# A change to a kernel

A Trainium2 kernel in raw Bass. Each change is traced through the code before it is run; then its result is given, and at the end why.

## The inputs

From the reference program:

~~~python
kernel_name = 'mk_decoder_postln_d2_seqx_r8_5b4922'
~~~

The reference program's inputs, by name, type and shape:

~~~text
x: float32 [8, 128, 256]
ctx_2048: float32 [8, 128, 256]
mask_BxSxS2_ff0: float32 [8, 128, 128]
L0_attn_Wq: float32 [256, 256]
L0_attn_bq: float32 [256]
L0_attn_Wk: float32 [256, 256]
L0_attn_bk: float32 [256]
L0_attn_Wv: float32 [256, 256]
L0_attn_bv: float32 [256]
L0_attn_Wo: float32 [256, 256]
L0_attn_bo: float32 [256]
L0_attn_alibi_slopes: float32 [16]
L0_xattn_ssm_kernel: float32 [16, 256]
L0_xattn_D: float32 [16]
L0_ffn_router_w: float32 [256, 8]
L0_ffn_router_b: float32 [8]
L0_ffn_expert_w: float32 [8, 256, 256]
L0_ffn_expert_b: float32 [8, 256]
L0_ffn_out_w: float32 [256, 256]
L0_ffn_out_b: float32 [256]
L1_attn_Wq: float32 [256, 256]
L1_attn_Wk: float32 [256, 256]
L1_attn_Wv: float32 [256, 256]
L1_attn_Wo: float32 [256, 256]
L1_attn_gamma: float32 [16]
L1_attn_beta: float32 [16]
L1_xattn_wq: float32 [256, 256]
L1_xattn_bq: float32 [256]
L1_xattn_wk: float32 [256, 256]
L1_xattn_bk: float32 [256]
L1_xattn_wv: float32 [256, 256]
L1_xattn_bv: float32 [256]
L1_xattn_wo: float32 [256, 256]
L1_xattn_bo: float32 [256]
L1_ffn_w_gate: float32 [1024, 256]
L1_ffn_w_up: float32 [1024, 256]
L1_ffn_w_down: float32 [256, 1024]
~~~

## The kernel

This version passes the check below. Parts that the changes do not touch are left out, as marked.

~~~python
from contextlib import ExitStack
import concourse.bass as bass
from concourse import mybir
F32 = mybir.dt.float32
BF16 = mybir.dt.bfloat16
ALU = mybir.AluOpType
ACT = mybir.ActivationFunctionType
AX = mybir.AxisListType
B, S, D = 8, 128, 256
H, HD = 16, 16
PAD = 32
LANES, GROUPS = 4, 4
KC = D // 128
MH, MD = 16, 8
E = 8
FF = 1024
FC = FF // 128
LN_EPS = 1e-5
Q_EPS = 1e-8
ACT_EPS = 1e-5
ROUND = 1.5 * 2.0 ** 23
A, MIX, MOE, LIN, CROSS, FFN = range(6)
ATT = {A: 0, LIN: 1, CROSS: 2}
STG = {A: 0, MOE: 1, LIN: 2}
SEMAPHORES = """
x_staged xt_ps xt qk_ps v_ps q_pad k_pad v qt_ps kt_ps qt kt scores scores_read exped probs
pv pv_sb sum_ps rec o_n ot_ps ot out_ps
ln_sum ln_stats ln_mv ln_var ln_rstd x xb den hold stored const_ready pads_ready
qk_c qk_sq qk_var qk_sd qk_rstd
kv y_ps y_q mixed mix_xt_ps mix_xt mix_out_ps toep_ready
moe_xt_ps moe_xt logits gate_logits gate_max gate_shift gate_exp gate_gt gate_eq gate_tie gate_sum
gate_rank gate_top gate_total gate_rec gates h_ps gelu moe_acc moe_ot_ps moe_ot moe_out_ps
bias_parts lin_prep lin_ready cross_prep cross_ready w_int w_int_ps w_scale_ps
x_amax x_scale x_rec x_clip x_add x_int o_amax o_scale o_rec o_clip o_add o_int
ctx_free q_scaled ctx_staged masked maxed  cross_exped pt_ps pt out_scaled
ffn_abs ffn_abs_ps ffn_mean ffn_inv ffn_fac ffn_low ffn_high ffn_ready ffn_xt_ps ffn_xt up_ps silu hid_f ht_ps ht had_ps had_sb gate_ps up_kept
fly1 fly2 z_amax z_scale z_prod z_rec z_prep z_clip z_add z_int zt_ps zt ffn_out_ps x_prep
""".split()
LOADS = "x x_rest const a a_small ctx toep moe moe_small moe_bias lin cross mask ffn0 ffn1 ffn2".split()
def loop(eng, visit, first):
    with eng.Fori(first // 2, B // 2) as t:
        visit(2 * t, 0)
        visit(2 * t + 1, 1)
OPEN, REST = "open", "rest"
def join(tail, last, head, first, after=None, opens=0):
    for k in range(max(last - B + 1, first)):
        if k < opens:
            head(k, k % 2, OPEN)
        if B + k <= last:
            tail(B + k, k % 2)
        if k < opens:
            head(k, k % 2, REST)
        elif k < first:
            head(k, k % 2)
        if after is not None:
            after(k)
def at(s, skew):
    e = s - skew
    return e if not isinstance(s, int) or 0 <= e < B else None
def half_of(n, j):
    return 2 * n - 1 + j
def past(e, first):
    return not isinstance(e, int) or e >= first
def build(nc, t_in, out):
    st = ExitStack()
    with st:
        def sb(name, shape, dt=F32):
            return st.enter_context(nc.sbuf_tensor(name, shape, dt))
        def psum(name, shape, dt=F32):
            return st.enter_context(nc.psum_tensor(name, shape, dt))
        x_res = sb("x_res", [128, B, D])
        ctx_t = sb("ctx_t", [128, KC, B, S])
        mask_sb = sb("mask_sb", [128, B, S])
        ident = sb("ident", [128, 128])
        ident_h = sb("ident_h", [128, 128], BF16)
        keep = sb("keep", [128, 128])
        had = sb("had", [128, 3, 128])
        pos = sb("pos", [128, 2])
        ones = sb("ones", [128, 128])
        neghalf = sb("neghalf", [128, 2 * H])
        euler = sb("euler", [128, E])
        lower = sb("lower", [128, E, E])
        a_wqk = sb("a_wqk", [128, KC, 2 * D])
        a_wv = sb("a_wv", [128, KC, D])
# ... lines 85 to 200 left out
        g2 = psum("g2", [128, 512])
        g3 = psum("g3", [128, 512])
        m = {n: st.enter_context(nc.semaphore(n)) for n in SEMAPHORES}
        load = {n: st.enter_context(nc.semaphore("load_" + n)) for n in LOADS}
        block = st.enter_context(nc.Block())
        def entry(t, b):
            return t[:, b, :] if isinstance(b, int) else t[:, bass.ds(b, 1), :]
        def heads(ap):
            return ap.rearrange("p (h d) -> p h d", d=HD)
        def half(ap):
            return ap.bitcast(BF16)
        @block.sync
        def _(sp):
            def get(dst, name, group):
                sp.dma_start(dst, t_in[name]).then_inc(load[group], 16)
# ... lines 216 to 258 left out
        def _(pe):
            def turn(dst, src, idm, n=KC):
                for c in range(n):
                    last = pe.transpose(dst[:, c * 128:(c + 1) * 128], src[:, c * 128:(c + 1) * 128], idm[:, :])
                return last
            def product(dst, lhs_t, w):
                n = w.shape[1]
                for c in range(n):
                    last = pe.matmul(dst, lhs_t[:, c * 128:(c + 1) * 128], w[:, c, :], start=(c == 0), stop=(c == n - 1))
                return last
            def attention(layer, base, stage_base):
                cross = layer == CROSS
                idm = ident_h if cross else ident
                def weighted_sum(v, vp, halves=(0, 1)):
                    w = probs_t if cross else probs[:, vp, :]
                    pe.wait_ge(m["v"], base + (min(v + 2, B) if isinstance(v, int) else v + 2))
                    for j in halves:
                        if cross:
                            pe.wait_ge(m["pt"], half_of(v + 1, j))
                        else:
                            pe.wait_ge(m["probs"], half_of(base + v + 1, j))
                        for g in range(GROUPS):
                            for i in (2 * j, 2 * j + 1):
                                last = pe.matmul(g2[32 * i:32 * i + 32, g * S:(g + 1) * S], v_aug[:, vp, LANES * g + i, :],
                                                 w[:, i * 512 + g * S:i * 512 + (g + 1) * S], start=True, stop=True)
                    if j == 1:
                        last.then_inc(m["pv"], 1)
                def project(f, p):
                    if cross:
                        pe.wait_ge(m["ctx_staged"], f + 1)
                        ctx = ctx_s[:, p, :, :].rearrange("p c s -> p (c s)")
                        product(g1[:, D:2 * D], ctx, c_wk[:, :, :])
                        pe.wait_ge(m["xt"], base + f + 1)
                        product(g1[:, 0:D], xi_t[:, p, :], c_wint[:, 0, :, :]).then_inc(m["qk_ps"], 1)
                    else:
                        pe.wait_ge(m["xt"], base + f + 1)
                        product(g1[:, :], x_t[:, p, :], (a_wqk if layer == A else l_wqk)[:, :, :]).then_inc(m["qk_ps"], 1)
                def project_values(f, p):
                    first = isinstance(f, int) and f == 0
                    if cross:
                        if first:
                            pe.wait_ge(m["pv_sb"], base)
                        ctx = ctx_s[:, p, :, :].rearrange("p c s -> p (c s)")
                        product(g2[:, 0:D], ctx, c_wv[:, :, :]).then_inc(m["v_ps"], 1)
                    else:
                        if layer == LIN and first:
                            pe.wait_ge(m["moe_ot"], B - 1)
                        product(g2[:, 0:D], x_t[:, p, :], (a_wv if layer == A else l_wv)[:, :, :]).then_inc(m["v_ps"], 1)
                def turn_sums(z, p):
                    if layer > A or past(z, 1):
                        pe.wait_ge(m["ln_sum"], layer * B + z)
                    pe.wait_ge(m["pv_sb"], base + z + 1)
                    turn(g3, o_sum[:, p, :], ident, GROUPS).then_inc(m["sum_ps"], 1)
                def turn_heads(z, p):
                    if cross:
                        pe.wait_ge(m["o_int"], z + 1)
                        turn(half(g3[:, 0:128]), oi[:, p, :], idm).then_inc(m["ot_ps"], 1)
                    else:
                        pe.wait_ge(m["o_n"], base + z + 1)
                        turn(g3, o_n[:, p, :], idm).then_inc(m["ot_ps"], 1)
                def output(z, p):
                    pe.wait_ge(m["ot"], base + z + 1)
                    if cross:
                        product(g3[:, D:2 * D], oi_t[:, p, :], c_wint[:, 1, :, :]).then_inc(m["out_ps"], 1)
                    else:
                        product(g3[:, D:2 * D], o_t[:, p, :], (a_wo if layer == A else l_wo)[:, :, :]).then_inc(m["out_ps"], 1)
                def turn_qk(f, p):
                    n = base + f + 1
                    pe.wait_ge(m["q_pad"], n)
                    turn(g0, q_pad[:, p, :, :].rearrange("p h d -> p (h d)"), ident, GROUPS).then_inc(m["qt_ps"], 1)
                    pe.wait_ge(m["k_pad"], n)
                    turn(g1, k_pad[:, p, :, :].rearrange("p h d -> p (h d)"), ident, GROUPS).then_inc(m["kt_ps"], 1)
                def score(f, v, p):
                    n = base + f + 1
                    pe.wait_ge(m["qt"], n)
                    pe.wait_ge(m["kt"], n)
                    rows = HD + 2 if layer == A else HD
                    for j in range(2):
                        if cross and v is not None:
                            pe.wait_ge(m["pt"], half_of(v + 1, j))
                        elif cross:
                            pe.wait_ge(m["scores_read"], 4 * B)
                        elif past(f, 1):
                            pe.wait_ge(m["scores_read"], half_of(n - 1, j))
                        elif layer == LIN:
                            pe.wait_ge(m["gelu"], E // 2 * B)
                        for g in range(GROUPS):
# ... lines 346 to 351 left out
                def turn_weights(v, vp):
                    for j in range(2):
                        pe.wait_ge(m["cross_exped"], half_of(v + 1, j))
                        for i in (2 * j, 2 * j + 1):
                            last = turn(sc[:, i, :], probs[:, vp, i * 512:(i + 1) * 512], ident, GROUPS)
                        last.then_inc(m["pt_ps"], 1)
                def visit(s, p, part=None):
                    f, v, z = at(s, 0), at(s, 1), at(s, 2)
                    if f is not None and part != REST:
                        if cross:
                            pe.wait_ge(m["x_int"], f + 1)
                            turn(half(g0[:, 0:128]), xi[:, p, :], idm).then_inc(m["xt_ps"], 1)
                        else:
                            pe.wait_ge(m["x_staged"], stage_base + f + 1)
                            turn(g0, xs[:, p, :], idm).then_inc(m["xt_ps"], 1)
                    if z is not None:
                        turn_sums(z, p)
                    if f is not None and part != REST:
                        project(f, p)
                    if part == OPEN:
                        return
                    if layer == A and z is not None:
                        turn_heads(z, p)
                    if f is not None:
                        project_values(f, p)
                    if layer == LIN and z is not None:
                        turn_heads(z, p)
                    if layer == LIN and v is not None:
                        weighted_sum(v, 1 - p, (0,))
                    if z is not None and not cross:
                        output(z, p)
                    if cross and f is None and z is not None:
                        turn_heads(z, p)
                        output(z, p)
                    if f is not None:
                        turn_qk(f, p)
                    if layer == LIN and v is not None:
                        weighted_sum(v, 1 - p, (1,))
                    if layer == A and v is not None:
                        weighted_sum(v, 1 - p)
                    if cross and v is not None:
                        turn_weights(v, 1 - p)
                    if cross and f is not None and z is not None:
                        turn_heads(z, p)
                        output(z, p)
                    if f is not None:
                        score(f, v, p)
                    if cross and v is not None:
                        weighted_sum(v, 1 - p)
                return visit
            pe.wait_ge(load["const"], 48)
            pe.wait_ge(load["a"], 48)
            visit_a = attention(A, 0, 0)
            join(None, 0, visit_a, 2)
            loop(pe, visit_a, 2)
            def cross_weights():
# ... lines 408 to 420 left out
            def convolve(h):
                pe.wait_ge(m["kv"], KC * (h + 1))
                if h >= 2:
                    pe.wait_ge(m["y_q"], KC * (h - 1))
                r = h % 2
                pe.matmul(sc[:, 2 * r, :], toep[:, h, 0:128], kv[:, r, 0, :], start=True, stop=True).then_inc(m["y_ps"], 1)
                pe.matmul(sc[:, 2 * r + 1, :], toep[:, h, 128:256], kv[:, r, 0, :], start=True, stop=False)
                pe.matmul(sc[:, 2 * r + 1, :], toep[:, h, 0:128], kv[:, r, 1, :], start=False, stop=True).then_inc(m["y_ps"], 1)
            pe.wait_ge(m["toep_ready"], 2)
            pe.wait_ge(m["scores_read"], 2 * B)
            for b in range(B):
                if b == B - 1:
                    convolve(0)
                pe.wait_ge(m["x"], b + 1)
                if b >= 2:
                    pe.wait_ge(m["mix_xt"], b - 1)
                turn((g0, g1)[b % 2], x_res[:, b, :], ident).then_inc(m["mix_xt_ps"], 1)
            convolve(1)
            pe.wait_ge(m["mix_xt"], B)
            cross_weights()
            for h in range(2, MH):
                convolve(h)
            pe.wait_ge(m["mixed"], KC * MH)
            for b in range(B):
                if b >= 2:
                    pe.wait_ge(m["ln_sum"], MIX * B + b - 1)
                for c in range(KC):
                    last = pe.transpose((g2, g3)[b % 2][:, c * 128:(c + 1) * 128], o_all[:, c, b, :], ident[:, :])
                last.then_inc(m["mix_out_ps"], 1)
            def visit_moe(s, p):
                f, z = at(s, 0), at(s, 2)
                if f is not None:
                    pe.wait_ge(m["x_staged"], STG[MOE] * B + f + 1)
                    turn(g0, xs[:, p, :], ident).then_inc(m["moe_xt_ps"], 1)
                if z is not None:
                    pe.wait_ge(m["moe_acc"], E * z + E)
                    if isinstance(z, int) and z == B - 1:
                        pe.wait_ge(m["v"], B + 1)
                    turn(g2, o_n[:, p, :], ident).then_inc(m["moe_ot_ps"], 1)
                if f is not None:
                    pe.wait_ge(m["moe_xt"], f + 1)
                    product(g1[:, 0:E], x_t[:, p, :], router_w[:, :, :]).then_inc(m["logits"], 1)
                    for q in range(E // 2):
                        if past(f, 1):
                            pe.wait_ge(m["gelu"], 4 * f - 3 + q)
                        cols = slice(2 * q * D, 2 * (q + 1) * D)
                        pe.matmul(sc[:, q, :], row_sel_h[:, q, :], moe_b3[:, :], start=True, stop=False)
                        for c in range(KC):
                            last = pe.matmul(sc[:, q, :], x_t[:, p, c * S:(c + 1) * S], moe_w[:, c, cols],
                                             start=False, stop=(c == KC - 1))
                        last.then_inc(m["h_ps"], 1)
                        if q == 0 and z is not None:
                            moe_out(z, p)
                else:
                    moe_out(z, p)
            def moe_out(z, p):
                if past(z, 1):
                    pe.wait_ge(m["ln_sum"], MOE * B + z)
                pe.wait_ge(m["moe_ot"], z + 1)
                product(g3[:, 0:D], o_t[:, p, :], out_w[:, :, :]).then_inc(m["moe_out_ps"], 1)
            pe.wait_ge(m["bias_parts"], 6)
            pe.wait_ge(m["cross_ready"], 2)
            pe.wait_ge(load["moe"], 32)
            pe.wait_ge(load["moe_small"], 64)
            join(None, 0, visit_moe, 2)
            loop(pe, visit_moe, 2)
            pe.wait_ge(m["lin_ready"], 1)
            pe.wait_ge(load["lin"], 80)
            visit_lin = attention(LIN, B, STG[LIN] * B)
            def ternary_mean(k, first):
                pe.wait_ge(m["ffn_abs"], k + 1)
                for i in range(first, k + 1):
                    last = pe.matmul(g0[:, i:i + 1], ones[:, :], f_abs[:, i:i + 1], start=True, stop=True)
                last.then_inc(m["ffn_abs_ps"], 1)
                pe.wait_ge(m["ffn_mean"], 1 if k == 1 else 2)
            def after(k):
                if k == 1:
                    ternary_mean(1, 0)
            join(visit_moe, B + 1, visit_lin, 2, after, 2)
            loop(pe, visit_lin, 2)
            visit_cross = attention(CROSS, 2 * B, 0)
            def after(k):
                if k == 1:
                    ternary_mean(2, 2)
            join(visit_lin, B + 1, visit_cross, 2, after, 2)
            loop(pe, visit_cross, 2)
            def rotated(v, p, j):
                if isinstance(v, int) and v == 0 and j == 1:
                    pe.wait_ge(m["ln_sum"], FFN * B)
                if past(v, 1):
                    pe.wait_ge(m["had_sb"], half_of(v, j))
                for q in range(2):
                    dst = (g2, g3)[j][:, q * 256:(q + 1) * 256]
                    lo, hi = (f_ht[:, p, c * 128:(c + 1) * 128] for c in (2 * j + q, 2 * j + q + 4))
                    pe.matmul(dst, lo, had[:, 0:2, :], start=True, stop=False)
                    last = pe.matmul(dst, hi, had[:, 1:3, :], start=False, stop=True)
                last.then_inc(m["had_ps"], 1)
            def visit_ffn(s, p):
                f, v, z = at(s, 0), at(s, 1), at(s, 2)
                if v is not None:
                    pe.wait_ge(m["hid_f"], v + 1)
                    if z is not None and past(z, 1):
                        pe.wait_ge(m["ln_sum"], FFN * B + z)
                    for j in range(2):
                        turn((g0, g1)[j], f_h[:, 1 - p, j * 512:(j + 1) * 512], ident, FC // 2).then_inc(m["ht_ps"], 1)
                    pe.wait_ge(m["ht"], half_of(v + 1, 0))
                if f is not None:
                    pe.wait_ge(m["x_int"], B + f + 1)
                    turn(half(g0[:, 0:128]), xi[:, p, :], ident_h).then_inc(m["ffn_xt_ps"], 1)
                if v is not None:
                    pe.wait_ge(m["ht"], half_of(v + 1, 1))
                    rotated(v, 1 - p, 0)
                if f is not None:
                    pe.wait_ge(m["ffn_xt"], f + 1)
                    if past(f, 1):
                        pe.wait_ge(m["hid_f"], f)
# ... lines 537 to 547 left out
                if z is not None:
# ... lines 549 to 551 left out
                    product(g0[:, D:2 * D], f_zt[:, p, :], f_down[:, :, :]).then_inc(m["ffn_out_ps"], 1)
            def after(k):
                if k == 0:
                    pe.wait_ge(load["mask"], 32)
            join(visit_cross, B + 1, visit_ffn, 2, after)
            loop(pe, visit_ffn, 2)
            join(visit_ffn, B + 1, None, 0)
        @block.scalar
        def _(act):
            def attention(layer, base):
                def banks(j):
                    return sc[:, 2 * j:2 * j + 2, :].rearrange("p i n -> p (i n)")
                def weights(p, j):
                    return probs[:, p, j * 1024:(j + 1) * 1024]
                def summed(v, vp):
                    act.wait_ge(m["pv"], base + v + 1)
                    act.activation(o_sum[:, vp, :], g2[:, :], ACT.Copy).then_inc(m["pv_sb"], 1)
                def turned(n, p):
                    act.wait_ge(m["qt_ps"], n)
                    act.activation(q_t[:, p, :], g0[:, :], ACT.Copy).then_inc(m["qt"], 1)
                    act.wait_ge(m["kt_ps"], n)
                    act.activation(k_t[:, p, :], g1[:, :], ACT.Copy).then_inc(m["kt"], 1)
                def visit(s, p, part=None):
                    f, v = at(s, 0), at(s, 1)
                    n = base + f + 1 if f is not None else None
                    if layer == CROSS:
                        if f is not None and part != REST:
                            act.wait_ge(m["xt_ps"], n)
                            act.activation(xi_t[:, p, :], half(g0[:, 0:128]), ACT.Copy).then_inc(m["xt"], 1)
                        if part == OPEN:
                            return
                        if v is not None:
                            for j in range(2):
                                act.wait_ge(m["maxed"], half_of(v + 1, j))
                                for h in range(j * H // 2, (j + 1) * H // 2):
                                    w = probs[:, 1 - p, h * S:(h + 1) * S]
                                    last = act.activation(w, w, ACT.Exp, bias=mx[:, 1 - p, h:h + 1])
                                last.then_inc(m["cross_exped"], 1)
                        if f is not None:
                            turned(n, p)
                        if v is not None:
                            for j in range(2):
                                act.wait_ge(m["pt_ps"], half_of(v + 1, j))
                                act.activation(probs_t[:, j * 1024:(j + 1) * 1024], banks(j), ACT.Copy).then_inc(m["pt"], 1)
                        if v is not None:
                            summed(v, 1 - p)
                        return
                    if layer == LIN and f is not None:
                        act.wait_ge(m["qk_c"], f + 1)
                        act.activation(qk_sq[:, p, :], qk_c[:, p, :], ACT.Square).then_inc(m["qk_sq"], 1)
                        act.wait_ge(m["qk_var"], f + 1)
                        act.activation(qk_sd[:, p, :], qk_var[:, p, :], ACT.Sqrt, scale=1.0 / HD, bias=eps_col[:, :])\
                           .then_inc(m["qk_sd"], 1)
                    if f is not None:
                        turned(n, p)
                    if v is not None:
                        summed(v, 1 - p)
                    if f is not None:
                        for j in range(2):
                            act.wait_ge(m["scores"], half_of(n, j))
                            if layer == A:
                                act.activation(weights(p, j), banks(j), ACT.Tanh, scale=1.0 / (30.0 * HD ** 0.5))\
                                   .then_inc(m["scores_read"], 1)
                                act.wait_ge(m["scores_read"], half_of(n, j))
                                act.activation(weights(p, j), weights(p, j), ACT.Exp, scale=30.0).then_inc(m["exped"], 1)
                            else:
                                act.activation(weights(p, j), banks(j), ACT.Square, scale=HD ** -0.5).then_inc(m["scores_read"], 1)
                return visit
            visit_a = attention(A, 0)
            join(None, 0, visit_a, 2)
            loop(act, visit_a, 2)
            join(visit_a, B, None, 0)
            for b in range(B):
                act.wait_ge(m["mix_xt_ps"], b + 1)
                act.activation(q_all[:, :, b, :], (g0, g1)[b % 2][:, 0:D].rearrange("p (c s) -> p c s", c=KC), ACT.Copy)\
                   .then_inc(m["mix_xt"], 1)
            act.wait_ge(m["w_int_ps"], 1)
            act.activation(c_wint[:, :, :, :].rearrange("p w c n -> p (w c n)"), half(g0[:, :]), ACT.Copy).then_inc(m["cross_ready"], 1)
            act.wait_ge(m["w_scale_ps"], 1)
            act.activation(c_swb[:, :, :].rearrange("p w n -> p (w n)"), g1[:, :], ACT.Copy).then_inc(m["cross_ready"], 1)
            def visit_moe(s, p):
                f = at(s, 0)
                if f is not None:
                    for q in range(E // 2):
                        act.wait_ge(m["h_ps"], 4 * f + q + 1)
                        act.activation(expert_h[:, p, q, :], sc[:, q, :], ACT.Gelu_apprx_tanh).then_inc(m["gelu"], 1)
            join(None, 0, visit_moe, 2)
            loop(act, visit_moe, 2)
            visit_lin = attention(LIN, B)
            join(None, 0, visit_lin, 2)
            loop(act, visit_lin, 2)
            visit_cross = attention(CROSS, 2 * B)
            join(visit_lin, B, visit_cross, 2, None, 2)
            loop(act, visit_cross, 2)
            def rotated(v, p, j):
                act.wait_ge(m["had_ps"], half_of(v + 1, j))
                act.activation(f_w[:, p, j * 512:(j + 1) * 512], (g2, g3)[j][:, :], ACT.Copy).then_inc(m["had_sb"], 1)
            def visit_ffn(s, p):
                f, v, z = at(s, 0), at(s, 1), at(s, 2)
                if v is not None:
                    for j in range(2):
                        act.wait_ge(m["ht_ps"], half_of(v + 1, j))
                        act.activation(f_ht[:, 1 - p, j * 512:(j + 1) * 512], (g0, g1)[j][:, :], ACT.Copy).then_inc(m["ht"], 1)
                if f is not None:
                    act.wait_ge(m["ffn_xt_ps"], f + 1)
                    act.activation(xi_t[:, p, :], half(g0[:, 0:128]), ACT.Copy).then_inc(m["ffn_xt"], 1)
                if v is not None:
                    rotated(v, 1 - p, 0)
                if f is not None:
                    act.wait_ge(m["gate_ps"], f + 1)
                    act.activation(f_silu[:, p, :], sc[:, 0:2, :].rearrange("p i n -> p (i n)"), ACT.Silu,
                                   scale=fs[:, p, 2:3]).then_inc(m["silu"], 1)
                if v is not None:
                    rotated(v, 1 - p, 1)
                if z is not None:
                    act.wait_ge(m["zt_ps"], z + 1)
                    act.activation(f_zt[:, p, :], half(g1[:, :]), ACT.Copy).then_inc(m["zt"], 1)
            join(visit_cross, B, visit_ffn, 2)
            loop(act, visit_ffn, 2)
            join(visit_ffn, B + 1, None, 0)
        @block.gpsimd
        def _(pool):
            pool.memset(ones[:, :], 1.0).then_inc(m["const_ready"], 1)
            pool.memset(neghalf[:, :], -0.5).then_inc(m["const_ready"], 1)
# ... lines 676 to 678 left out
            def power(dst, base, exponent, done):
                pool.tensor_tensor(dst, base, exponent, ALU.pow).then_inc(done, 1)
            def norms(layer, skew, bias=None):
                def visit(s, p, part=None):
                    if part == REST:
                        return
                    f, z = at(s, 0), at(s, skew)
                    zp = (p + skew) % 2
                    if layer == MOE and f is not None:
                        pool.wait_ge(m["gate_shift"], f + 1)
                        power(ge[:, p, :], euler[:, :], gs[:, p, :], m["gate_exp"])
                    if layer == CROSS and f is not None:
                        if past(f, 2):
                            pool.wait_ge(m["v_ps"], 2 * B + f - 1)
                            pool.sem_inc(m["ctx_free"], 1)
                        src = ctx_t[:, :, f, :] if isinstance(f, int) else ctx_t[:, :, bass.ds(f, 1), :]
                        pool.tensor_copy(ctx_s[:, p, :, :], src).then_inc(m["ctx_staged"], 1)
                    if z is not None:
                        if bias is not None:
                            pool.tensor_tensor(xb[:, zp, :], entry(x_res, z), bias, ALU.add).then_inc(m["xb"], 1)
                        n = layer * B + z + 1
                        pool.wait_ge(m["ln_var"], n)
                        power(rstd[:, zp:zp + 1], veps[:, zp:zp + 1], neghalf[:, 0:1], m["ln_rstd"])
                return visit
            def products(h):
                ch = slice(MD * h, MD * (h + 1))
                if h >= 2:
                    pool.wait_ge(m["y_ps"], 2 * (h - 1))
                for c in range(KC):
                    k = ctx_t[:, c, :, ch]
                    pool.tensor_tensor(kv[:, h % 2, c, :].rearrange("p (b i j) -> p b i j", b=B, i=MD),
                                       k.unsqueeze(3).to_broadcast([128, B, MD, MD]),
                                       k.unsqueeze(2).to_broadcast([128, B, MD, MD]), ALU.mult).then_inc(m["kv"], 1)
# ... lines 712 to 717 left out
            pool.tensor_tensor(toep[:, :, 0:128], toep[:, :, 0:128], direct, ALU.add).then_inc(m["toep_ready"], 1)
            pool.wait_ge(load["ctx"], 16)
            pool.wait_ge(m["bias_parts"], 6)
            products(0)
            products(1)
            pool.wait_ge(load["x"], 16)
            pool.wait_ge(load["x_rest"], 16)
            pool.wait_ge(load["a_small"], 32)
            visit_a = norms(A, 2, a_bias[:, 3, :])
            join(None, 0, visit_a, 2)
            loop(pool, visit_a, 2)
            join(visit_a, B + 1, None, 0)
            for h in range(2, MH):
                products(h)
            for j in range(2):
                cols = slice(j * B // 2, (j + 1) * B // 2)
                pool.wait_ge(m["ln_var"], MIX * B + (j + 1) * B // 2)
                pool.tensor_tensor(mix_rstd[:, cols], mix_veps[:, cols], neghalf[:, 0:B // 2], ALU.pow).then_inc(m["ln_rstd"], B // 2)
            pool.wait_ge(load["moe_small"], 64)
            visit_moe = norms(MOE, 2, out_b[:, :])
            join(None, 0, visit_moe, 2)
            pool.wait_ge(m["x"], MOE * B)
            loop(pool, visit_moe, 2)
            visit_lin = norms(LIN, 2)
            join(visit_moe, B + 1, visit_lin, 2)
            loop(pool, visit_lin, 2)
            pool.wait_ge(load["cross"], 64)
            visit_cross = norms(CROSS, 3, c_bias[:, 3, :])
            def after(k):
                if k == 1:
                    pool.wait_ge(m["x"], CROSS * B)
            join(visit_lin, B + 1, visit_cross, 4, after, 2)
            loop(pool, visit_cross, 4)
            visit_ffn = norms(FFN, 3)
            join(visit_cross, B + 2, visit_ffn, 4)
            loop(pool, visit_ffn, 4)
            join(visit_ffn, B + 2, None, 0)
        @block.vector
        def _(dve):
            def stage(layer, b, p):
                if layer > A:
                    dve.wait_ge(m["x"], (layer - 1) * B + b + 1)
                elif isinstance(b, int) and b == 1:
                    dve.wait_ge(load["x_rest"], 16)
                dve.tensor_scalar(xs[:, p, :], entry(x_res, b), 1.0, None, ALU.mult).then_inc(m["x_staged"], 1)
            def to_integers(src, big8, dst, scalar, factor, lo, hi, clip, add, done, n):
                dve.tensor_scalar(big8, src, scalar, factor, ALU.mult, ALU.mult).then_inc(clip, 1)
                dve.wait_ge(clip, n)
                dve.tensor_scalar(big8, big8, lo, hi, ALU.max, ALU.min).then_inc(add, 1)
                dve.wait_ge(add, n)
                dve.tensor_scalar(dst, big8, ROUND, -ROUND, ALU.add, ALU.add).then_inc(done, 1)
            def int8_scale(am, s, p, done):
                dve.tensor_scalar(s[:, p:p + 1], am[:, p:p + 1], 1.0 / 127.0, Q_EPS, ALU.mult, ALU.max).then_inc(done, 1)
            def norm_stats(n, p):
                dve.wait_ge(m["ln_sum"], n)
                dve.bn_stats(stats[:, p, :], y[:, p, :]).then_inc(m["ln_stats"], 1)
                dve.wait_ge(m["ln_stats"], n)
                dve.sem_inc(m["hold"], 1)
                dve.bn_aggr(mv[:, p, :], stats[:, p, :]).then_inc(m["ln_mv"], 1)
                dve.wait_ge(m["ln_mv"], n)
                dve.tensor_scalar(veps[:, p:p + 1], mv[:, p, 1:2], LN_EPS, None, ALU.add).then_inc(m["ln_var"], 1)
            def norm_apply(b, n, p):
                dve.wait_ge(m["ln_rstd"], n)
                dve.tensor_scalar(entry(x_res, b), y[:, p, :], mv[:, p, 0:1], rstd[:, p:p + 1],
                                  ALU.subtract, ALU.mult).then_inc(m["x"], 1)
            def attention(layer, base):
                bias = c_bias if layer == CROSS else a_bias
                def causal(p, j):
                    w = probs[:, p, j * 1024:(j + 1) * 1024].rearrange("p (h s) -> p h s", s=S)
                    dve.tensor_tensor(w, w, keep[:, :].unsqueeze(1).to_broadcast([128, H // 2, S]), ALU.mult).then_inc(m["probs"], 1)
                def normalise(z, p):
# ... lines 789 to 791 left out
                    total = weighted[:, :, HD]
                    if layer == LIN:
                        dve.tensor_scalar(den[:, p, :], total, LN_EPS, None, ALU.add).then_inc(m["den"], 1)
                        dve.wait_ge(m["den"], z + 1)
# ... lines 796 to 800 left out
                def values(f, p):
                    dve.wait_ge(m["v_ps"], base + f + 1)
                    dst = v_aug[:, p, :, 0:HD]
                    if layer == LIN:
                        dve.tensor_copy(dst, heads(g2[:, 0:D])).then_inc(m["v"], 1)
                    else:
                        dve.tensor_tensor(dst, heads(g2[:, 0:D]), heads(bias[:, 2, :]), ALU.add).then_inc(m["v"], 1)
                def keys(p):
                    dve.tensor_tensor(k_pad[:, p, :, 0:HD], heads(g1[:, D:2 * D]), heads(bias[:, 1, :]), ALU.add).then_inc(m["k_pad"], 1)
                def queries(p):
                    dve.tensor_tensor(q_pad[:, p, :, 0:HD], heads(g1[:, 0:D]), heads(bias[:, 0, :]), ALU.add).then_inc(m["q_pad"], 1)
                def heads_out(z, p):
                    dve.wait_ge(m["ot_ps"], base + z + 1)
                    dve.tensor_copy(o_t[:, p, :], g3[:, 0:D]).then_inc(m["ot"], 1)
                def visit_cross(s, p, part=None):
                    f, v, z, o = at(s, 0), at(s, 1), at(s, 2), at(s, 3)
                    op = 1 - p
# ... lines 818 to 851 left out
                    if f_in is not None:
# ... lines 853 to 855 left out
                        dve.tensor_scalar(xi[:, p, :], x8[:, p, :], ROUND, -ROUND, ALU.add, ALU.add).then_inc(m["x_int"], 1)
                    if part == OPEN:
                        return
                    if v is not None:
                        rows = mask_sb[:, v, :].unsqueeze(1) if isinstance(v, int) else mask_sb[:, bass.ds(v, 1), :]
                        for j in range(2):
                            w = probs[:, op, j * 1024:(j + 1) * 1024].rearrange("p (h s) -> p h s", s=S)
# ... lines 863 to 904 left out
                def visit(s, p, part=None):
                    f, v, z = at(s, 0), at(s, 1), at(s, 2)
                    probs_ready = m["exped" if layer == A else "scores_read"]
                    n = base + f + 1 if f is not None else None
                    if f is not None and part != REST:
                        stage(layer, f, p)
                        dve.wait_ge(m["xt_ps"], n)
                        dve.tensor_copy(x_t[:, p, :], g0[:, 0:D]).then_inc(m["xt"], 1)
                    if part == OPEN:
                        return
                    if z is not None:
                        normalise(z, p)
                    if v is not None:
                        dve.wait_ge(probs_ready, half_of(base + v + 1, 0))
                        causal(1 - p, 0)
                        if layer == LIN:
                            dve.wait_ge(probs_ready, half_of(base + v + 1, 1))
                            causal(1 - p, 1)
                    if f is not None:
                        dve.wait_ge(m["qk_ps"], n)
                        if layer == A:
                            queries(p)
                            keys(p)
                        else:
                            groups = qk_c[:, p, :].rearrange("p (g d) -> p g d", d=HD)
                            dve.tensor_tensor(groups, g1[:, :].rearrange("p (g d) -> p g d", d=HD),
                                              beta[:, :].unsqueeze(1).to_broadcast([128, 2 * H, HD]), ALU.add).then_inc(m["qk_c"], 1)
                    if f is not None and layer == LIN:
                        values(f, p)
                    if z is not None:
                        heads_out(z, p)
                    if f is not None:
                        if layer == A:
                            values(f, p)
                        else:
                            dve.wait_ge(m["qk_sq"], f + 1)
                            dve.tensor_reduce(qk_var[:, p, :], qk_sq[:, p, :].rearrange("p (g d) -> p g d", d=HD), AX.X, ALU.add)\
                               .then_inc(m["qk_var"], 1)
                    if f is not None and layer == LIN:
                        dve.wait_ge(m["qk_sd"], f + 1)
                        dve.reciprocal(qk_rstd[:, p, :], qk_sd[:, p, :]).then_inc(m["qk_rstd"], 1)
                        dve.wait_ge(m["qk_rstd"], f + 1)
                        for j, (dst, done) in enumerate(((q_pad, m["q_pad"]), (k_pad, m["k_pad"]))):
                            dve.tensor_tensor(dst[:, p, :, 0:HD], heads(qk_c[:, p, j * D:(j + 1) * D]),
                                              qk_rstd[:, p, j * H:(j + 1) * H].unsqueeze(2).to_broadcast([128, H, HD]),
                                              ALU.mult).then_inc(done, 1)
                    if v is not None and layer == A:
                        dve.wait_ge(probs_ready, half_of(base + v + 1, 1))
                        causal(1 - p, 1)
                    if z is not None:
                        nz = layer * B + z + 1
                        dve.wait_ge(m["out_ps"], base + z + 1)
                        if layer == A:
                            dve.wait_ge(m["xb"], z + 1)
                            dve.tensor_tensor(y[:, p, :], g3[:, D:2 * D], xb[:, p, :], ALU.add).then_inc(m["ln_sum"], 1)
                        else:
                            dve.tensor_tensor(y[:, p, :], g3[:, D:2 * D], entry(x_res, z), ALU.add).then_inc(m["ln_sum"], 1)
                        norm_stats(nz, p)
                        norm_apply(z, nz, p)
                return visit_cross if layer == CROSS else visit
            dve.memset(q_pad[:, :, :, :], 0.0).then_inc(m["pads_ready"], 1)
            dve.memset(k_pad[:, :, :, :], 0.0).then_inc(m["pads_ready"], 1)
# ... lines 967 to 976 left out
            def bias_parts():
                dve.wait_ge(load["moe_bias"], 48)
                dve.tensor_copy(row_sel_h[:, :, :], row_sel[:, :, :]).then_inc(m["bias_parts"], 1)
                for k in range(2):
                    dve.tensor_copy(moe_part, moe_b).then_inc(m["bias_parts"], 1)
                    dve.wait_ge(m["bias_parts"], 2 * k + 2)
                    dve.scalar_tensor_tensor(moe_b, moe_part, part_sel[:, k:k + 1], moe_b, ALU.mult, ALU.add).then_inc(m["bias_parts"], 1)
                    dve.wait_ge(m["bias_parts"], 2 * k + 3)
                dve.tensor_copy(moe_b3[:, :], moe_b).then_inc(m["bias_parts"], 1)
            def feature_map_weights():
                dve.wait_ge(load["lin"], 80)
                W = l_wqk[:, :, :].rearrange("p c (g d) -> p (c g) d", d=HD)
                G = KC * 2 * H
# ... lines 990 to 1011 left out
            def cross_integers():
                rows = c_raw[:, :, :, :].rearrange("p w c n -> p (w c) n")
                ints = c_int[:, :, :, :].rearrange("p w c n -> p (w c) n")
                dve.wait_ge(m["cross_prep"], 11)
                dve.tensor_scalar(rows, rows, -127.0, 127.0, ALU.max, ALU.min).then_inc(m["cross_prep"], 1)
                dve.wait_ge(m["cross_prep"], 12)
                dve.tensor_scalar(ints, rows, ROUND, -ROUND, ALU.add, ALU.add).then_inc(m["w_int"], 1)
            dve.wait_ge(load["x"], 16)
            visit_a = attention(A, 0)
            def after(k):
                if k == 0:
                    bias_parts()
                elif k == 2:
                    feature_map_weights()
                elif k == 3:
                    cross_scales()
            join(None, 0, visit_a, 4, after)
            loop(dve, visit_a, 4)
            def after(k):
                if k == 0:
                    cross_integers()
            join(visit_a, B + 1, None, 0, after)
            dve.wait_ge(m["mix_xt"], B)
            for h in range(MH):
# ... lines 1036 to 1061 left out
            def mixed_out(j):
                for b in range(j * B // 2, (j + 1) * B // 2):
                    dve.wait_ge(m["ln_rstd"], n0 + (j + 1) * B // 2)
                    dve.tensor_scalar(x_res[:, b, :], x_res[:, b, :], mix_mv[:, b, 0:1], mix_rstd[:, b:b + 1],
                                      ALU.subtract, ALU.mult).then_inc(m["x"], 1)
# ... lines 1067 to 1084 left out
            def weigh(f, p):
                n = f + 1
                dve.wait_ge(m["gate_rank"], n)
                dve.wait_ge(m["gate_exp"], n)
                dve.scalar_tensor_tensor(gtop[:, p, :], grank[:, :], 1.5, ge[:, p, :], ALU.is_lt, ALU.mult).then_inc(m["gate_top"], 1)
                dve.wait_ge(m["gate_top"], n)
                dve.tensor_reduce(gtot[:, p:p + 1], gtop[:, p, :], AX.X, ALU.add).then_inc(m["gate_total"], 1)
                dve.wait_ge(m["gate_total"], n)
                dve.reciprocal(grec[:, p:p + 1], gtot[:, p:p + 1]).then_inc(m["gate_rec"], 1)
                dve.wait_ge(m["gate_rec"], n)
                dve.tensor_scalar(gates[:, p, :], gtop[:, p, :], grec[:, p:p + 1], None, ALU.mult).then_inc(m["gates"], 1)
            def gated_sum(f, p, q):
                dve.wait_ge(m["gelu"], 4 * f + q + 1)
                for j in range(2):
                    e = 2 * q + j
                    src = expert_h[:, p, q, j * D:(j + 1) * D]
                    if e == 0:
                        dve.tensor_scalar(o_n[:, p, :], src, gates[:, p, 0:1], None, ALU.mult).then_inc(m["moe_acc"], 1)
                    else:
                        dve.wait_ge(m["moe_acc"], E * f + e)
                        dve.scalar_tensor_tensor(o_n[:, p, :], src, gates[:, p, e:e + 1], o_n[:, p, :],
                                                 ALU.mult, ALU.add).then_inc(m["moe_acc"], 1)
            def visit_moe(s, p):
                f, v, z = at(s, 0), at(s, 1), at(s, 2)
                if f is not None:
# ... lines 1110 to 1112 left out
                if z is not None:
                    dve.wait_ge(m["moe_ot_ps"], z + 1)
                    dve.tensor_copy(o_t[:, p, :], g2[:, 0:D]).then_inc(m["moe_ot"], 1)
                if v is not None:
                    gated_sum(v, 1 - p, 0)
# ... lines 1118 to 1134 left out
            dve.wait_ge(load["moe_small"], 64)
            def after(k):
                if k == 0:
                    mixed_out(1)
            join(None, 0, visit_moe, 2, after)
            loop(dve, visit_moe, 2)
            def ternary_sum(k):
                dve.wait_ge(load[f"ffn{k}"], 16)
                dve.tensor_reduce(f_abs[:, k:k + 1], w_stage[:, 2048 * (k % 2):2048 * (k % 2 + 1)], AX.X, ALU.add,
                                  apply_absolute_value=True).then_inc(m["ffn_abs"], 1)
            def ternary_scale(first, last, n):
                ks = slice(first, last + 1)
                dve.wait_ge(m["ffn_abs_ps"], n)
                dve.tensor_scalar(f_mean[:, ks], g0[:, ks], 1.0 / (D * FF), ACT_EPS, ALU.mult, ALU.max).then_inc(m["ffn_mean"], 1)
                dve.wait_ge(m["ffn_mean"], n)
                dve.reciprocal(f_inv[:, ks], f_mean[:, ks]).then_inc(m["ffn_inv"], 1)
                for k in range(first, last + 1):
                    dve.tensor_scalar(f_fac[:, k:k + 1], f_mean[:, k:k + 1], 1.0 / (4096.0 if k == 1 else 128.0), None, ALU.mult)\
                       .then_inc(m["ffn_fac"], 1)
                dve.wait_ge(m["ffn_inv"], n)
            def ternary(k):
                src = w_stage[:, 2048 * (k % 2):2048 * (k % 2 + 1)]
                dst = w_tern[:, 2048 * k:2048 * (k + 1)]
                dve.tensor_scalar(src, src, f_inv[:, k:k + 1], -1.0, ALU.mult, ALU.max).then_inc(m["ffn_low"], 1)
                dve.wait_ge(m["ffn_low"], k + 1)
                dve.tensor_scalar(src, src, 1.0, ROUND, ALU.min, ALU.add).then_inc(m["ffn_high"], 1)
                dve.wait_ge(m["ffn_high"], k + 1)
                dve.tensor_scalar(dst, src, ROUND, None, ALU.subtract).then_inc(m["ffn_ready"], 1)
            def after(k):
                if k == 1:
                    ternary_sum(0)
                    ternary_sum(1)
                    ternary_scale(0, 1, 1)
                elif k >= 2:
                    ternary(k - 2)
            visit_lin = attention(LIN, B)
            join(visit_moe, B + 1, visit_lin, 4, after, 2)
            loop(dve, visit_lin, 4)
            def after(k):
                if k == 0:
                    ternary_sum(2)
                elif k == 1:
                    ternary_scale(2, 2, 2)
                    ternary(2)
            visit_cross = attention(CROSS, 2 * B)
            dve.wait_ge(load["mask"], 32)
            join(visit_lin, B + 1, visit_cross, 4, after, 2)
            loop(dve, visit_cross, 4)
            def quantise_x(f, p):
                c = fs[:, p, :]
                x = entry(x_res, f)
                dve.wait_ge(m["x"], (FFN - 1) * B + f + 1)
                dve.sem_inc(m["hold"], 1)
                dve.tensor_reduce(amax[:, p:p + 1], x, AX.X, ALU.max, apply_absolute_value=True).then_inc(m["x_amax"], 1)
                dve.wait_ge(m["x_amax"], B + f + 1)
                dve.tensor_scalar(c[:, 0:1], amax[:, p:p + 1], ACT_EPS, None, ALU.max).then_inc(m["x_scale"], 1)
                dve.wait_ge(m["x_scale"], B + f + 1)
                dve.reciprocal(c[:, 1:2], c[:, 0:1]).then_inc(m["x_rec"], 1)
                dve.tensor_scalar(c[:, 2:3], c[:, 0:1], f_fac[:, 0:1], None, ALU.mult).then_inc(m["x_prep"], 1)
                dve.tensor_scalar(c[:, 3:4], c[:, 0:1], f_fac[:, 1:2], None, ALU.mult).then_inc(m["x_prep"], 1)
                dve.wait_ge(m["x_rec"], B + f + 1)
                to_integers(x, x8[:, p, :], xi[:, p, :], c[:, 1:2], 128.0, -128.0, 127.0,
                            m["x_clip"], m["x_add"], m["x_int"], B + f + 1)
            def rotate(z, p):
                n, c = z + 1, fs[:, p, :]
                w, u, zz = f_w[:, p, :], f_u[:, p, :], f_z[:, p, :]
                dve.wait_ge(m["had_sb"], half_of(n, 1))
                dve.tensor_tensor(u[:, 0:512], w[:, 0:512], w[:, 512:1024], ALU.add).then_inc(m["fly1"], 1)
                dve.tensor_tensor(u[:, 512:1024], w[:, 0:512], w[:, 512:1024], ALU.subtract).then_inc(m["fly1"], 1)
                dve.wait_ge(m["fly1"], 2 * n)
                a, b, d = (t.rearrange("p (a b n) -> p a b n", a=2, b=2) for t in (u, u, zz))
                dve.tensor_tensor(d[:, :, 0, :], a[:, :, 0, :], b[:, :, 1, :], ALU.add).then_inc(m["fly2"], 1)
                dve.tensor_tensor(d[:, :, 1, :], a[:, :, 0, :], b[:, :, 1, :], ALU.subtract).then_inc(m["fly2"], 1)
                dve.wait_ge(m["fly2"], 2 * n)
                dve.tensor_reduce(c[:, 4:5], zz, AX.X, ALU.max, apply_absolute_value=True).then_inc(m["z_amax"], 1)
                dve.wait_ge(m["z_amax"], n)
                dve.tensor_scalar(c[:, 5:6], c[:, 4:5], c[:, 8:9], ACT_EPS, ALU.mult, ALU.max).then_inc(m["z_scale"], 1)
                dve.wait_ge(m["z_scale"], n)
# ... lines 1213 to 1239 left out
            dve.wait_ge(m["ffn_fac"], 3)
            join(visit_cross, B + 2, visit_ffn, 4)
            loop(dve, visit_ffn, 4)
            join(visit_ffn, B + 2, None, 0)
def kernel(**inputs):
    import numpy as np
    import concourse.bacc as bacc
    from concourse.bass_utils import run_bass_kernel_spmd
    def arr(name):
        return np.asarray(inputs[name])
    def rows_in(w):
        return w.T.reshape(-1, 128, w.shape[0]).transpose(1, 0, 2)
    def on_all(*vs):
        return np.stack([np.broadcast_to(v, (128,) + v.shape) for v in vs], 1)
# ... lines 1254 to 1259 left out
    data = {
# ... lines 1261 to 1288 left out
        "part_sel": np.tile(np.array([[0, 0], [-1, 0], [-1, -1]]), (E // 2, 1)),
# ... lines 1290 to 1292 left out
    for name, v in data.items():
        v = np.ascontiguousarray(v, np.float32)
        arrays["in_" + name] = v
        aps[name] = nc.dram_tensor("in_" + name, v.shape, F32, kind="ExternalInput").ap()
    out = nc.dram_tensor("out_0_dram", (B, S, D), F32, kind="ExternalOutput").ap()
# ... lines 1298 to 1300 left out
~~~

## The check

Each version is built for the chip and then run in the instruction-level simulator with its race detector on. The run must end, and the outputs must be finite and agree with the reference within bounds. A version can fail by a data race, a semaphore race, a deadlock, NaN or inf, wrong values, a read of memory that it has not written, or a refusal by the build. The simulator fills memory that was never written with NaN and refuses most reads of bytes that still belong to an earlier tile. The race detector takes semaphore waits and drains, with what follows from them, as order. Queue order serves between TensorE's matmuls and transposes, except in the row-tile case below; on another engine it does not order a compute instruction's write after an earlier compute instruction's read, whatever the distance. It also counts as data races, when nothing orders them, two engines on one PSUM bank and 32-partition quadrant, reads included; two matmuls from different row tiles of one tiling mode into one bank and quadrant; and two Pool instructions in which different Q7 cores both read or both write the same 16 partitions, the cores being counted from each operand's start partition. A wait on an engine's compute instruction covers its earlier compute instructions. Most reads of SBUF or PSUM bytes last written under another tensor's name are refused, padding included.

## Change 1, to the kernel above

~~~diff
--- before.py
+++ after.py
@@ -42,15 +42,18 @@
         visit(2 * t, 0)
         visit(2 * t + 1, 1)
 OPEN, REST = "open", "rest"
-def join(tail, last, head, first, after=None, opens=0):
+def join(tail, last, head, first, after=None, order=None):
     for k in range(max(last - B + 1, first)):
-        if k < opens:
+        opened = order == OPEN and k < first and k < 2
+        if opened:
             head(k, k % 2, OPEN)
+        if order == "all" and k < first:
+            head(k, k % 2)
         if B + k <= last:
             tail(B + k, k % 2)
-        if k < opens:
+        if opened:
             head(k, k % 2, REST)
-        elif k < first:
+        elif order != "all" and k < first:
             head(k, k % 2)
         if after is not None:
             after(k)
@@ -294,15 +297,12 @@
                         pe.wait_ge(m["xt"], base + f + 1)
                         product(g1[:, :], x_t[:, p, :], (a_wqk if layer == A else l_wqk)[:, :, :]).then_inc(m["qk_ps"], 1)
                 def project_values(f, p):
-                    first = isinstance(f, int) and f == 0
                     if cross:
-                        if first:
+                        if isinstance(f, int) and f == 0:
                             pe.wait_ge(m["pv_sb"], base)
                         ctx = ctx_s[:, p, :, :].rearrange("p c s -> p (c s)")
                         product(g2[:, 0:D], ctx, c_wv[:, :, :]).then_inc(m["v_ps"], 1)
                     else:
-                        if layer == LIN and first:
-                            pe.wait_ge(m["moe_ot"], B - 1)
                         product(g2[:, 0:D], x_t[:, p, :], (a_wv if layer == A else l_wv)[:, :, :]).then_inc(m["v_ps"], 1)
                 def turn_sums(z, p):
                     if layer > A or past(z, 1):
@@ -454,8 +454,10 @@
                     turn(g0, xs[:, p, :], ident).then_inc(m["moe_xt_ps"], 1)
                 if z is not None:
                     pe.wait_ge(m["moe_acc"], E * z + E)
+                    if isinstance(z, int) and z == B - 2:
+                        pe.wait_ge(m["v"], B + 1)
                     if isinstance(z, int) and z == B - 1:
-                        pe.wait_ge(m["v"], B + 1)
+                        pe.wait_ge(m["pv_sb"], B + 1)
                     turn(g2, o_n[:, p, :], ident).then_inc(m["moe_ot_ps"], 1)
                 if f is not None:
                     pe.wait_ge(m["moe_xt"], f + 1)
@@ -496,13 +498,13 @@
             def after(k):
                 if k == 1:
                     ternary_mean(1, 0)
-            join(visit_moe, B + 1, visit_lin, 2, after, 2)
+            join(visit_moe, B + 1, visit_lin, 2, after, "all")
             loop(pe, visit_lin, 2)
             visit_cross = attention(CROSS, 2 * B, 0)
             def after(k):
                 if k == 1:
                     ternary_mean(2, 2)
-            join(visit_lin, B + 1, visit_cross, 2, after, 2)
+            join(visit_lin, B + 1, visit_cross, 2, after, OPEN)
             loop(pe, visit_cross, 2)
             def rotated(v, p, j):
                 if isinstance(v, int) and v == 0 and j == 1:
@@ -641,7 +643,7 @@
             join(None, 0, visit_lin, 2)
             loop(act, visit_lin, 2)
             visit_cross = attention(CROSS, 2 * B)
-            join(visit_lin, B, visit_cross, 2, None, 2)
+            join(visit_lin, B, visit_cross, 2, None, OPEN)
             loop(act, visit_cross, 2)
             def rotated(v, p, j):
                 act.wait_ge(m["had_ps"], half_of(v + 1, j))
@@ -746,7 +748,7 @@
             def after(k):
                 if k == 1:
                     pool.wait_ge(m["x"], CROSS * B)
-            join(visit_lin, B + 1, visit_cross, 4, after, 2)
+            join(visit_lin, B + 1, visit_cross, 4, after, OPEN)
             loop(pool, visit_cross, 4)
             visit_ffn = norms(FFN, 3)
             join(visit_cross, B + 2, visit_ffn, 4)
@@ -1168,7 +1170,7 @@
                 elif k >= 2:
                     ternary(k - 2)
             visit_lin = attention(LIN, B)
-            join(visit_moe, B + 1, visit_lin, 4, after, 2)
+            join(visit_moe, B + 1, visit_lin, 4, after, "all")
             loop(dve, visit_lin, 4)
             def after(k):
                 if k == 0:
@@ -1178,7 +1180,7 @@
                     ternary(2)
             visit_cross = attention(CROSS, 2 * B)
             dve.wait_ge(load["mask"], 32)
-            join(visit_lin, B + 1, visit_cross, 4, after, 2)
+            join(visit_lin, B + 1, visit_cross, 4, after, OPEN)
             loop(dve, visit_cross, 4)
             def quantise_x(f, p):
                 c = fs[:, p, :]
~~~

### Trace

1. Hunks in order.
   - `join` loses `opens` and gains `order`: `OPEN` keeps the split head for k<2, and `"all"` puts the whole head before the tail.
   - `project_values` (PE, LIN) drops the `moe_ot` >= B-1 wait before its write of g2[:,0:D].
   - PE `visit_moe` waits `v` >= B+1 at z=6, and `pv_sb` >= B+1 at z=7, before `turn(g2, ...)`.
   - The MOE/LIN joins on PE and DVE become `"all"`.
   - The LIN/CROSS joins on PE, ACT, Pool and DVE become `OPEN`.

2. Callers of `join`. The old `opens=2` gave k=0,1 as OPEN, tail, REST. With `order=OPEN`, `opened = k < first and k < 2`, and first is 2 or 4, so the call sequence is the same; k=2,3 reach the `elif` as before. With `order=None`, `join(visit_a, B, None, 0)` has k<0 false, so the absent head is never called. No caller still passes an integer. The LIN/CROSS boundary is therefore unchanged.

3. New sequences, B=8.
   - PE: lin(0), moe(8), lin(1), moe(9), `ternary_mean(1,0)`.
   - DVE: lin(0), moe(8), lin(1), moe(9), after(1), lin(2), after(2), lin(3), after(3).
   - ACT: still moe(7), lin(0), lin(1).
   - Pool: still moe(8), lin(0), moe(9), lin(1), where the LIN visits do nothing because z is None.

4. Does lin(0) depend on the MoE tail that now follows it? DVE `stage` waits `x` >= 2*8+1 = 17, which MOE entry 0 supplies long before. PE turns xs[0] into g0; `xt` reaches 9; `project` fills g1; `project_values` fills g2 and `v_ps` reaches 9. DVE makes qk_c, then `values(0)` raises `v` to 9. ACT supplies qk_sq and qk_sd after the gelus of moe(7). `turn_qk` needs `q_pad`, `k_pad` >= 9, and `score` needs `qt`, `kt` >= 9 plus `gelu` >= 32. All four gelus of f=7 come from PE moe(7). Nothing here needs moe(8), so lin(0) completes.

5. Is the removed `moe_ot` >= 7 wait needed at lin(0)? The last g2 content is now z=5, from moe(7), since z=6 is turned only after lin(0). In moe(7), `moe_out(5)` waits `moe_ot` >= 6, so PE has already waited for DVE's copy of z=5 out of g2. The old constant would have deadlocked in the new order; its removal belongs with the move.

6. moe(8) on PE: z=6, `moe_acc` >= 56. `gated_sum(6)` belongs to DVE moe(7), which is earlier (its later q calls are left out). Then `v` >= 9: DVE `values(0)` has read g2, and DVE lin(0) precedes DVE moe(8), so no cycle. `turn(g2, ...)` brings `moe_ot_ps` to 7. `moe_out(6)` waits `ln_sum` >= 22, given by z=5 of moe(7), then `moe_ot` >= 7. DVE waits `moe_ot_ps` >= 7, copies, and runs `gated_sum(7)` up to `moe_acc` 64. Part of DVE `visit_moe` is left out.

7. lin(1) on PE: f=1, v=0. g0 held the transposed q of lin(0); `score(0)` waited for `qt` and `kt` >= 9, so ACT has read both g0 and g1. DVE's `stage` needs `x` >= 18, already met. `project_values(1)` overwrites g2; `moe_out(6)` waited `moe_ot` >= 7, so z=6 has been read. `weighted_sum(0, 0, (0,))` waits `v` >= 8+min(2,8) = 10, thus after DVE `values(1)` has read g2, and `probs` >= half_of(9,0) = 17. DVE supplies that after ACT's first Square, which `score(0)` feeds. Half 1 follows `turn_qk(1)` and brings `pv` to 9.

8. Can the new `pv_sb` >= 9 wait hang? ACT lin(1) does qk_sq, qk_sd, `turned(10)`, then `summed(0)` on `pv` >= 9, giving `pv_sb` 9 before its score reads. A supplied 8 of these. PE `score(1)` needs `qt`, `kt` >= 10 and `scores_read` >= 17 and 18, all from ACT work that needs nothing of moe(9). PE then reaches moe(9): `moe_acc` >= 64 comes from DVE moe(8), and `pv_sb` >= 9 arrives. Every edge points backwards.

9. Is that wait strong enough for g2? Before z=7's turn, the occupant is the whole bank of weighted sums for v=0. `summed` reads g2[:,:], and its own increment is the one awaited. The former `v` >= 9 would not have covered this read; the new pair does. ACT and PE therefore do not meet in the bank.

10. After moe(9): `moe_out(7)` waits `ln_sum` >= 23 (z=6, DVE moe(8)) for g3 and `moe_ot` >= 8 for g2. So lin(2)'s `project_values` finds g2 read. lin(2)'s `turn_sums(0)` waits `ln_sum` >= 24 before taking g3, and `pv_sb` >= 9. lin(3) waits `pv_sb` >= 10 through `turn_sums(1)` before g2 is rewritten. `ternary_mean` writes g0[:,0:2] after `score(1)` waited `qt` >= 10, and moe(9) leaves g0 alone. DVE answers it in after(1), which follows DVE moe(9).

11. SBUF slots under the new order.
    - x_t[0] and x_t[1] are written after `xt_ps` increments, which follow PE's matmuls of f=6 and f=7 in its queue.
    - xs[0], xs[1]: their MoE turns preceded `moe_xt_ps` waits on DVE.
    - o_n[1] for f=7 starts after `moe_ot_ps` >= 7, past the turn of z=5.
    - LIN o_n[0], o_t[0] come in lin(2), after z=6 and z=7 are turned.
    - y[0] and y[1] are reused in lin(2) and lin(3), with many DVE self-waits between, such as `qk_rstd`.
    - expert_h[1] is read at DVE moe(8), while ACT writes probs[1] only after `score(1)`, which needs DVE lin(1); even shared bytes would be in order. The allocations are left out.

12. Pool during this: moe(8) waits `ln_var` >= 23 and moe(9) `ln_var` >= 24, fed by DVE after lin(0) and after lin(1). DVE waits `ln_rstd` only inside those tails. No LIN head among 0 and 1 needs Pool. Each of `v` and `pv_sb` has a single incrementing engine, so the new waits admit one meaning. No operand changes its memory or dtype.

13. Weighing: the riskiest new access is z=7's `turn(g2, ...)` directly after lin(1)'s sums. `pe.wait_ge(m["pv_sb"], B + 1)` closes it, and `pe.wait_ge(m["v"], B + 1)` does so for z=6. As the Trainium skill's PSUM page states, engines collide by bank and quadrant, and every g2 hand-over checked has a completion wait. What remains is aliasing or sync-queue waits in left-out lines. The forecast is a pass.

Verdict before the run: it passes the check (chance of passing: 88 in 100).

### Result

The version passed the check.

## Why change 1 passed

A near version failed with a data race:

~~~text
PsumBankConflict: PSUM bank conflict (core 0): PE WRITE(g2) and the earlier Activation READ(g2) both use PSUM bank 6, partitions 0-31, and nothing orders them: the earlier instruction is Activation instruction #109 and engine PE is only synchronized with Activation instructions through #108.
Prior Instruction I-1871 : ACT Activation wait:S[pv]>=9 out=[dt.float32@o_sum_set:[[1024, 128], [1, 512]]] in=[dt.float32@g2_set:[[512, 128], [1, 512]], 0, 1, 0] func=ActivationFunctionType.Copy  update:S[pv_sb]++1
[cut]
~~~

From that version to this one:

~~~diff
--- before.py
+++ after.py
@@ -455,6 +455,8 @@
                 if z is not None:
                     pe.wait_ge(m["moe_acc"], E * z + E)
+                    if isinstance(z, int) and z == B - 2:
+                        pe.wait_ge(m["v"], B + 1)
                     if isinstance(z, int) and z == B - 1:
-                        pe.wait_ge(m["v"], B + 1)
+                        pe.wait_ge(m["pv_sb"], B + 1)
                     turn(g2, o_n[:, p, :], ident).then_inc(m["moe_ot_ps"], 1)
                 if f is not None:
~~~

The easiest place to break was PE's z=7 `turn(g2, o_n[:, p, :], ident)` in moe(9). In the new order it follows lin(1), whose `weighted_sum` fills g2; ACT's `summed` then reads `g2[:, :]` into `o_sum` and raises `pv_sb` to 9. `pe.wait_ge(m["pv_sb"], B + 1)` makes PE wait for that read.

The near version waited there on `v` >= 9, raised by DVE's `values(0)`, which says nothing of ACT. Its message fits: the unordered read is the Activation Copy that waits `S[pv]>=9`, reads g2 and updates `S[pv_sb]`, with PE synchronized only through #108, one instruction before #109. The part of the message shown does not print the PE instruction; by the code it is z=7's turn, the only PE write of g2 between those sums and lin(2), where `turn_sums` waits `pv_sb` >= 9.

The other added line, `v` >= 9 at z=6, repeats an order already there: lin(0)'s `turn_qk` waits `q_pad` >= 9, and DVE writes `q_pad` after `values`. No run of a version with only the `pv_sb` line is shown.

The deciding rule, that two engines on one PSUM bank and quadrant need an order, stands in the message and on the Trainium skill's PSUM page.

On a chip. No chip run of this version is shown, and a pass in the simulator leaves that open.

The trace in hindsight. The forecast was right. Step 9 decided it: it named `summed`'s read of g2 as the last use before z=7's turn and said the former `v` >= 9 "would not have covered this read", which the near version's run confirms. Step 13's credit to `v` >= 9 for z=6 is sound but not needed, since `q_pad` >= 9 in lin(0) already covers `values(0)`. Steps 6 and 11 leaned partly on left-out lines: the later `gated_sum` calls, the `xs` staging and the allocations. The pass settles the aliasing and sync-queue doubts for the simulator's checks.

To carry over. When visits of two phases that share a PSUM bank are reordered, find each other engine's new last read of the bank before each write and wait on the semaphore which that read itself, or a later compute instruction of the reader's own engine, raises.
